# A change to a kernel

A Trainium2 kernel in raw Bass. Each change is traced through the code before it is run; then its result is given, and at the end why.

## The inputs

From the reference program:

~~~python
kernel_name = 'mk_gnn_preln_d4_gnn_r8_9f9e7b'
~~~

The reference program's inputs, by name, type and shape:

~~~text
x: float32 [512, 512]
src: int32 [16384]
dst: int32 [16384]
L0_gnn_Wq: float32 [512, 512]
L0_gnn_bq: float32 [512]
L0_gnn_Wk: float32 [512, 512]
L0_gnn_bk: float32 [512]
L0_gnn_Wv: float32 [512, 512]
L0_gnn_bv: float32 [512]
L0_gnn_Wo: float32 [512, 512]
L0_gnn_bo: float32 [512]
L0_gnn_W1: float32 [512, 1024]
L0_gnn_b1: float32 [1024]
L0_gnn_W2: float32 [1024, 512]
L0_gnn_b2: float32 [512]
L0_gnn_g1: float32 [512]
L0_gnn_be1: float32 [512]
L0_gnn_g2: float32 [512]
L0_gnn_be2: float32 [512]
L1_gnn_wc: float32 [512, 512]
L1_gnn_wn: float32 [512, 512]
L1_gnn_bias: float32 [512]
L2_gnn_gate_W: float32 [512, 4]
L2_gnn_gate_b: float32 [4]
L2_gnn_Wl: float32 [4, 2, 512, 512]
L2_gnn_bl: float32 [4, 2, 512]
L2_gnn_Wr: float32 [4, 2, 512, 512]
L3_gnn_W: float32 [512, 512]
L3_gnn_b: float32 [512]
~~~

## The kernel

This version passes the check below. Parts that the changes do not touch are left out, as marked.

~~~python
from contextlib import ExitStack
import numpy as np
import concourse.bass as bass
from concourse import mybir
from concourse.alu_op_type import AluOpType as ALU
ACT = mybir.ActivationFunctionType
F32 = mybir.dt.float32
F32R = mybir.dt.float32r
F16 = mybir.dt.float16
BF16 = mybir.dt.bfloat16
I32 = mybir.dt.int32
AX_X = mybir.AxisListType.X
P = 128
EPS = 1e-5
TOP_K = 2
def build(nc, d, out):
    N, D = d["x"].shape
    E = d["src"].shape[0]
    NT = N // P
    DT = D // P
    FT = 2 * D // P
    CH = E // P
    HEADS = 8
    HD = D // HEADS
    PAIRS = HEADS // 2
    EXPERTS = d["L2_gnn_gate_W"].shape[1]
    SCALE = float(HD) ** -0.5
    HN = N // 2
    STEPS = 2 * NT
    DIRECT = 2
    HALF = N // 2
    DIGIT = 3
    ONE = 127 - 9
    UN = 8
    UW = 4
    ACT_CHUNKS = 4
    RING = 32
    SEGMENTS = CH // RING
    FAR = 2.0 ** 100
    W_SCALE = 2.0 ** (127 - ONE)
    assert N == D == 512 and NT == DT == 4 and HD == 64 and CH % RING == 0 and RING % UN == 0
    at = [-(-nc.sbuf_base // 32) * 32]
    def region(size):
        start = at[0]
        at[0] += size
        return start
    def place(name, shape, dt, offset):
        return nc.alloc_sbuf_tensor_at(name, shape, dt, offset=offset)
    MAT = NT * D * 4
    rW, rX, rH, rT, rCT, rQK, rVZ, rEP, rM = (region(k * MAT) for k in (6, 1, 1, 2, 2, 4, 4, 3, 1))
    rB, rBL, rS = region(4 * D * 4), region(2 * D * 4), region(2048 + 1280)
    stage = [place(f"w_stage{i}", [P, 4, D], F32, rW + i * MAT) for i in range(2)]
    w_hi = [place(f"w_hi{i}", [P, 4, D], F32R, rW + (2 + i) * MAT) for i in range(2)]
    w_lo = [place(f"w_lo{i}", [P, 4, D], F32R, rW + (4 + i) * MAT) for i in range(2)]
    x_sb = place("x_sb", [P, NT, D], F32, rX)
    h_sb = place("h_sb", [P, NT, D], F32, rH)
    w_q = place("w_q", [P, 4, D], F32, rW + 2 * MAT)
    w_k = place("w_k", [P, 4, D], F32, rW + 3 * MAT)
    w_o = place("w_o", [P, 4, D], F32, rW + 5 * MAT)
    w_v = place("w_v", [P, 4, D], F32, rT + MAT)
    T_sb = place("T_sb", [P, DT, N], F32, rT)
    att_sb = place("att_sb", [P, DT, N], F32, rT)
    T_hi = place("T_hi", [P, DT, N], F32R, rT)
    T_lo = place("T_lo", [P, DT, N], F32R, rT + MAT)
    ct_hi = place("ct_hi", [P, NT, N], F32R, rCT)
    ct_lo = place("ct_lo", [P, NT, N], F32R, rCT + MAT)
    loop_hi = place("loop_hi", [P, NT, N], F32R, rCT)
    loop_lo = place("loop_lo", [P, NT, N], F32, rCT + MAT)
    q_sb = place("q_sb", [P, PAIRS, N], F32, rQK)
    k_sb = place("k_sb", [P, PAIRS, N], F32, rQK + MAT)
    v_sb = place("v_sb", [P, NT, D], F32, rQK + 2 * MAT)
# ... lines 72 to 79 left out
    E_BUFS = 4
# ... lines 81 to 119 left out
    def little(name, shape, dt=F32):
        start = small[0]
        size = int(np.prod(shape[1:])) * (2 if dt == BF16 else 4)
        small[0] += -(-size // 32) * 32
        return place(name, shape, dt, start)
# ... lines 125 to 160 left out
    assert at[0] <= nc.sbuf_usable_end, (at[0], nc.sbuf_usable_end)
    def matrix(a, rows=slice(0, D), cols=slice(0, D)):
        return a[rows, cols].rearrange("(t p) n -> p t n", p=P)
    w1, w2 = d["L0_gnn_W1"], d["L0_gnn_W2"]
# ... lines 165 to 167 left out
    FIRST_EXPERT = len(units)
# ... lines 169 to 172 left out
    (W1A, W1B, W2A, W2B, WN, WC) = range(FIRST_EXPERT)
    W_LAST = len(units) - 1
# ... lines 175 to 180 left out
    def ln_no(k, t):
        return ln_order.index((k, t)) + 1
    out_order = [(k, t) for k in (LN0, LN3, LN4, LN5) for t in range(NT)]
    def ln_out_no(k, t):
        return out_order.index((k, t)) + 1
    T0, T1, T3, T4 = range(4)
    WHOLE = 1
    C_ROWS = (2, 3, 0, 1)
    def tr_no(k, t):
        return NT * k + t + 1
    def split_no(k, t):
        return NT * (k - T1) + t + 1
    ctx = ExitStack()
    with ctx:
        ps = ctx.enter_context(nc.psum_tensor("ps", [P, 8, 512], F32))
        def sem(name):
            return ctx.enter_context(nc.semaphore(name))
# ... lines 198 to 203 left out
        raw_in = {n: sem(f"w{n}_in") for n in "qkvo"}
# ... lines 205 to 237 left out
        q_done, q_made = sem("q_done"), sem("q_made")
        k_done, k_made = sem("k_done"), sem("k_made")
        v_done, v_made = sem("v_done"), sem("v_made")
        ones_made = sem("ones_made")
        zero_made = sem("zero_made")
        diag_made = sem("diag_made")
        coarse_made, max_read = sem("coarse_made"), sem("max_read")
        score_done, max_done, centred = sem("score_done"), sem("max_done"), sem("centred")
        exp_done, prob_done = sem("exp_done"), sem("prob_done")
        pv_done = sem("pv_done")
        att_made = sem("att_made")
        bo_added, b2_added, be2_added, bias1_added = sem("bo_added"), sem("b2_added"), sem("be2_added"), [sem(f"bias1_added{t}") for t in range(NT)]
        wo_done = sem("wo_done")
        c_tr, c_hi_made, c_lo_tr, c_lo_made = sem("c_tr"), sem("c_hi_made"), sem("c_lo_tr"), sem("c_lo_made")
        ff_done, ff_hi_made, ff_lo_made = sem("ff_done"), sem("ff_hi_made"), sem("ff_lo_made")
        w2_half_done, w2_done = sem("w2_half_done"), sem("w2_done")
        y2_read = sem("y2_read")
        beta_done, beta_hi_made, beta_lo_made = sem("beta_done"), sem("beta_hi_made"), sem("beta_lo_made")
        alpha_done, alpha_added = sem("alpha_done"), sem("alpha_added")
        gamma_done, x2_made = sem("gamma_done"), sem("x2_made")
# ... lines 258 to 282 left out
        for e in range(EXPERTS):
            w_spent += [(done, 4 * (e + 1)) for done in (hid_half_done, hid_done, z_done, own_done)]
        def w_free(u, first):
            if u < 2:
                return first
            if u == WN:
                return pv_done, 2 * STEPS
            return w_spent[u - 4] if u == WN + 2 else w_spent[u - 2]
        def home(u):
            return 2 if u == WN else u % 2
        def k_bank(j):
            return (4, 5, 6, 0)[j]
        def v_bank(t):
            return (2, 3, 1, 0)[t]
        def f32(t):
            return t.bitcast(F32)
        SLOT_BANK = (4, 6, 2)
        def slot_bank(i, g):
            return SLOT_BANK[(2 * i + g) % 3]
        def score_of(i, h):
            half = h // 2 % 2
            return ps[:, slot_bank(i, h // 4) + h % 2, half * HN:(half + 1) * HN]
        def group_scores(i, g):
            bank = slot_bank(i, g)
            return ps[:, bank:bank + 2, :].rearrange("p b (w n) -> p w b n", w=2)
        def wo_bank(t):
            return (6, 7, 4, 5)[t]
        def last_bank(t, half):
            return 0 if half == 1 else 4 + t
        def attended():
            return ps[:, 0:2, :].rearrange("p b (w n) -> p (b w) n", w=2)
        def probabilities(engine, i, heads):
            e = e_bufs[i % E_BUFS][:, heads]
            return engine.tensor_tensor(e, e, rsum[:, i % 2:i % 2 + 1, :].to_broadcast(list(e.shape)), ALU.mult)
        @block.sync
        def _(sp):
            for t in range(NT):
                sp.dma_start(x_sb[:, t, :], d["x"][t * P:(t + 1) * P, :]).then_inc(x_in[t], 16)
            sp.dma_start(w_q[:], matrix(d["L0_gnn_Wq"])).then_inc(raw_in["q"], 16)
            row_free = {B3: (v_made, NT)}
            def load_row(i):
                name, slot = rows_in[i]
                if i in row_free:
                    sp.wait_ge(*row_free[i])
                sp.dma_start(row[slot][:], d[name].unsqueeze(0).to_broadcast([P, D])).then_inc(row_in[slot], 16)
            def load_bl(e):
                if e >= 2:
                    sp.wait_ge(own_made, NT * (e - 1))
                sp.dma_start(row_bl[e % 2][:], d["L2_gnn_bl"][e, 1].unsqueeze(0).to_broadcast([P, D]))\
                  .then_inc(bl_in[e % 2], 16)
            def load_columns():
                with nc.allow_non_contiguous_dma("small per-partition vectors"):
                    for dst, src in ((bq, d["L0_gnn_bq"].rearrange("(j p) -> p j", p=P)),
                                     (bk, d["L0_gnn_bk"].rearrange("(j p) -> p j", p=P)),
                                     (b1[:], d["L0_gnn_b1"].rearrange("(j p) -> p j", p=P)),
                                     (gate_w[:], d["L2_gnn_gate_W"].rearrange("(t p) e -> p t e", p=P)),
                                     (gate_b[:], d["L2_gnn_gate_b"].unsqueeze(0).to_broadcast([P, EXPERTS]))):
                        sp.dma_start(dst, src).then_inc(cols_in, 16)
                    for e in range(EXPERTS):
                        sp.dma_start(bl0[:, e, :], d["L2_gnn_bl"][e, 0].rearrange("(j p) -> p j", p=P))\
                           .then_inc(cols_in, 16)
            sp.dma_start(w_k[:], matrix(d["L0_gnn_Wk"])).then_inc(raw_in["k"], 16)
            load_columns()
            sp.dma_start(w_v[:], matrix(d["L0_gnn_Wv"])).then_inc(raw_in["v"], 16)
            for i in (BV, GAMMA1, BETA1):
                load_row(i)
            sp.dma_start(w_o[:], matrix(d["L0_gnn_Wo"])).then_inc(raw_in["o"], 16)
            ahead = {W1B: [GAMMA2], FIRST_EXPERT + 1: [B3]}
            for u, src in enumerate(units):
                if u >= 2:
                    sp.wait_ge(lo_made, u - 1)
                sp.dma_start(stage[u % 2][:], src).then_inc(stage_in[u % 2], 16)
                for i in ahead.get(u, []):
                    load_row(i)
                if u in (WN, WC):
                    load_bl(u - WN)
                if u in (FIRST_EXPERT + 9, FIRST_EXPERT + 13):
                    load_bl((u - FIRST_EXPERT - 1) // 4)
            for t in range(NT - 1):
                sp.wait_ge(x4_made, t + 1)
                sp.dma_start(out[t * P:(t + 1) * P, :], x_sb[:, t, :]).then_inc(stored, 16)
            for half in range(2):
                sp.wait_ge(x4_made, NT + half)
                cols = slice(half * HN, (half + 1) * HN)
                sp.dma_start(out[(NT - 1) * P:NT * P, cols], x_sb[:, NT - 1, cols]).then_inc(stored, 16)
            sp.wait_ge(stored, 16 * (NT + 1))
        @block.gpsimd
        def _(gp):
# ... lines 371 to 380 left out
            def split_lo(u):
                gp.wait_ge(hi_made, u + 1)
                gp.wait_ge(*w_free(u, (wo_done, NT)))
                s, h = u % 2, home(u)
                gp.tensor_tensor(w_lo[h][:, 0:2], stage[s][:, 0:2], f32(w_hi[h][:, 0:2]), ALU.subtract)
                gp.tensor_tensor(w_lo[h][:, 2:4], stage[s][:, 2:4], f32(w_hi[h][:, 2:4]), ALU.subtract)\
                  .then_inc(lo_made, 1)
            def split_lo_tile(u, k):
                if k == 0:
                    gp.wait_ge(hi_made, u + 1)
                s = u % 2
                ins = gp.tensor_tensor(w_lo[s][:, k], stage[s][:, k], f32(w_hi[s][:, k]), ALU.subtract)
                if k == DT - 1:
                    ins.then_inc(lo_made, 1)
            def add_bias1(t):
                gp.wait_ge(ln_out, ln_out_no(LN3, t))
                gp.dma_start(x_sb[:, t, :], d["L1_gnn_bias"].unsqueeze(0).to_broadcast([P, D]), accum_op=ALU.add)\
                  .then_inc(bias1_added[t], 16)
            def rstd_of(k):
                for t in range(NT):
                    power(ln_no(k, t))
            def power(n):
                gp.wait_ge(ln_var, n)
                gp.tensor_tensor(rstd[:, n - 1:n], vareps[:, n - 1:n], half_neg, ALU.pow).then_inc(ln_rstd, 1)
            def add_row(name, target, done):
                gp.dma_start(target[:], d[name].unsqueeze(0).unsqueeze(0).to_broadcast([P, NT, D]),
                             accum_op=ALU.add).then_inc(done, 16)
# ... lines 408 to 410 left out
            gp.tensor_copy(inner_dst[:], inner[:, 1, :]).then_inc(edge_cast, 1)
            gp.tensor_copy(edge_m[:], inner[:]).then_inc(onehot_act, 1)
            power(ln_no(LN0, NT - 1))
            gp.wait_ge(part_made, 2)
            gp.tensor_tensor(part_no[:, 1, :], part_no[:, 0, :], part_no[:, 1, :], ALU.add).then_inc(part_made, 1)
            gp.wait_ge(part_made, 3)
            gp.tensor_scalar(edge_w[:].bitcast(I32), part_no[:, 1, :], DIGIT * 2.0 ** 23, ONE * 2.0 ** 23, ALU.mult,
                             ALU.add).then_inc(weight_made, 1)
            gp.wait_ge(total_ask, 1)
            for k in range(DT - 1):
                split_lo_tile(W1A, k)
            gp.wait_ge(sums_made, 1)
            split_lo_tile(W1A, DT - 1)
            gp.wait_ge(ln_out, ln_out_no(LN0, NT - 1))
            add_row("L0_gnn_be2", x_sb, be2_added)
            gp.wait_ge(tr_done, tr_no(T0, NT - 1))
            add_row("L0_gnn_bo", h_sb, bo_added)
            for i in range(1, STEPS):
                e, pairs = e_bufs[i % E_BUFS], pair_sums[i % 2]
                gp.wait_ge(sums_made, max(i - 1, 1))
                for g in range(2):
                    gp.wait_ge(exp_done, 2 * i + g + 1)
                    gp.tensor_tensor(pairs[:, :, 2 * g:2 * g + 2].rearrange("p n h -> p h n"), e[:, 4 * g:4 * g + 2],
                                     e[:, 4 * g + 2:4 * g + 4], ALU.add).then_inc(pairs_made, 1)
            rstd_of(LN1)
            gp.wait_ge(h_ready, NT)
            split_lo(W1B)
            gp.memset(ones[:], 1.0).then_inc(ones_made, 1)
            gp.wait_ge(pow_ask, 1)
            gp.tensor_tensor(isd[:], deg_1[:], half_neg.to_broadcast([P, NT]), ALU.pow).then_inc(pow_made, 1)
            gp.wait_ge(tr_done, tr_no(T1, NT - 1))
            add_row("L0_gnn_b2", h_sb, b2_added)
            split_lo(W2A)
            split_lo(W2B)
# ... lines 445 to 452 left out
            rstd_of(LN4)
            gp.wait_ge(tr_lo, split_no(T4, NT - 1))
            for u in range(FIRST_EXPERT + 1, W_LAST + 1):
                split_lo(u)
            rstd_of(LN5)
        @block.scalar
        def _(act):
            def split_hi(u):
                act.wait_ge(stage_in[u % 2], 16 * (u // 2 + 1))
                act.wait_ge(*w_free(u, ((q_done, DT), (k_done, DT))[u % 2]))
                nc.scalar.activation(w_hi[home(u)][:], stage[u % 2][:], ACT.Copy).then_inc(hi_made, 1)
            def normalise(k, t, dst, src, func):
                n = ln_no(k, t)
                act.wait_ge(ln_scale, ln_out_no(k, t))
                nc.scalar.activation(dst[:, t, :], src[:, t, :], func, scale=rstd[:, n - 1:n],
                                     bias=shift[:, n - 1:n]).then_inc(ln_out, 1)
            def transposed_hi(k, bank, only=None):
                for t in range(NT) if only is None else [only]:
                    act.wait_ge(tr_done, tr_no(k, t))
                    place_of = wo_bank(t) if k == T1 else bank + t
                    nc.scalar.activation(T_hi[:, :, t * P:(t + 1) * P],
                                         ps[:, place_of, :].rearrange("p (k n) -> p k n", k=DT),
                                         ACT.Copy).then_inc(tr_hi, 1)
            act.dma_start(edge_i[:, 0, :], d["src"].rearrange("(p c) -> p c", p=P)).then_inc(edges_in, 16)
            act.dma_start(edge_i[:, 1, :], d["dst"].rearrange("(p c) -> p c", p=P)).then_inc(edges_in, 16)
# ... lines 478 to 492 left out
            def whole_T(t):
                act.wait_ge(tr_done, tr_no(T0, t))
                nc.scalar.activation(T_sb[:, :, t * P:(t + 1) * P], ps[:, t, :].rearrange("p (k n) -> p k n", k=DT),
                                     ACT.Copy).then_inc(T_made, 1)
            for t in range(NT - 1):
                normalise(LN0, t, h_sb, x_sb, ACT.Relu)
# ... lines 499 to 507 left out
            for j in range(PAIRS):
                act.wait_ge(q_done, j + 1)
                nc.scalar.activation(q_sb[:, j, :], ps[:, j, :], ACT.Identity, bias=bq[:, j:j + 1])\
                  .then_inc(q_made, 1)
            packed_one_hots(2 * RING, RING)
            packed_one_hots(3 * RING, RING)
            for j in range(PAIRS):
                act.wait_ge(k_done, j + 1)
                nc.scalar.activation(k_sb[:, j, :], ps[:, k_bank(j), :], ACT.Identity, bias=bk[:, j:j + 1])\
                  .then_inc(k_made, 1)
            split_hi(W1A)
            act.wait_ge(digits_made, 1)
            nc.scalar.activation(ct_hi[:], digits[:], ACT.Copy, accum_out=checked[:, 0:1]).then_inc(ct_hi_made, 1)
            def exponentials(i):
                for g in range(2):
                    if i >= E_BUFS:
                        act.wait_ge(pv_done, 2 * (i - E_BUFS) + g + 1)
                    act.wait_ge(centred, 2 * i + g + 1)
                    heads = e_bufs[i % E_BUFS][:, g * HEADS // 2:(g + 1) * HEADS // 2]
                    nc.scalar.activation(heads.rearrange("p (w b) n -> p w b n", w=2), group_scores(i, g), ACT.Exp,
                                         scale=SCALE).then_inc(exp_done, 1)
            def attended_out(half):
                act.wait_ge(pv_done, 2 * NT * (half + 1))
                nc.scalar.activation(att_sb[:, :, half * HN:(half + 1) * HN], attended(), ACT.Copy)\
                  .then_inc(att_made, 1)
            def coarse_scores(i, g):
                act.wait_ge(score_done, 2 * i + g + 1)
                if i >= 1:
                    act.wait_ge(max_read, i)
                heads = s_bf[:, g * HEADS // 2:(g + 1) * HEADS // 2]
                nc.scalar.activation(heads.rearrange("p (w b) n -> p w b n", w=2), group_scores(i, g), ACT.Copy)\
                  .then_inc(coarse_made, 1)
            coarse_scores(0, 0)
            for i in range(STEPS):
                exponentials(i)
                if i == 0:
                    coarse_scores(1, 0)
                if DIRECT <= i + 1 < STEPS:
                    coarse_scores(i + 1, 1)
                if i == NT + 2:
                    attended_out(0)
                if i + 2 < STEPS:
                    coarse_scores(i + 2, 0)
            attended_out(1)
            for t in range(NT // 2):
                transposed_hi(T1, None, t)
            for n, s in enumerate(C_ROWS):
                act.wait_ge(c_tr, n + 1)
                nc.scalar.activation(c_hi[:, s, :], ps[:, s, :], ACT.Copy).then_inc(c_hi_made, 1)
            for t in range(NT // 2, NT):
                transposed_hi(T1, None, t)
            split_hi(W1B)
            for j in range(FT):
# ... lines 561 to 567 left out
            for t in range(NT):
                normalise(LN3, t, h_sb, x_sb, ACT.Relu)
                if t == 0:
# ... lines 571 to 573 left out
                    act.wait_ge(deg_done, 1)
                    nc.scalar.activation(inv_in_row[:], ps[:, 6, :], ACT.Copy).then_inc(deg_made, 1)
                transposed_hi(T3, 4, t)
                if t == NT - 2:
                    split_hi(WC)
            for t in range(NT):
                act.wait_ge(beta_done, t + 1)
                nc.scalar.activation(R_hi[:, t, :], ps[:, t, :], ACT.Copy).then_inc(beta_hi_made, 1)
            split_hi(FIRST_EXPERT)
            split_hi(FIRST_EXPERT + 1)
            for t in range(NT):
                normalise(LN4, t, h_sb, x_sb, ACT.Relu)
                act.wait_ge(ln_out, ln_out_no(LN4, t))
                nc.scalar.activation(R4_hi[:, t, :], h_sb[:, t, :], ACT.Copy).then_inc(hr_hi_made, 1)
                if t >= 1:
                    transposed_hi(T4, 0, t - 1)
            transposed_hi(T4, 0, NT - 1)
            for j in range(DT):
                act.wait_ge(agg_sum, j + 1)
                nc.scalar.activation(agg_hi[:, j, :], tmp[:, j, :], ACT.Copy).then_inc(agg_hi_made, 1)
                if j == 0:
                    act.wait_ge(gate_rows_done, 1)
# ... lines 596 to 599 left out
            for e in range(EXPERTS):
# ... lines 601 to 607 left out
                for t in range(NT):
                    act.wait_ge(z_done, NT * e + t + 1)
                    nc.scalar.activation(z_hi[:, t, :], ps[:, 4 + t, :], ACT.Copy).then_inc(z_hi_made, 1)
                split_hi(u + 4)
                if e == 0:
                    nc.scalar.activation(loop_hi[:], f32(c_hi[:]), ACT.Copy).then_inc(loop_copied, 1)
                if e == EXPERTS - 1:
                    act.wait_ge(bl_in[e % 2], 16 * (e // 2 + 1))
                    for t in range(NT):
                        act.wait_ge(x3_made, NT * e)
                        nc.scalar.activation(part[:, t, :], row_bl[e % 2][:], ACT.Copy, scale=gate[:, t, e:e + 1])                          .then_inc(bl_gated, 1)
                    break
                for t in range(NT):
# ... lines 621 to 627 left out
            for t in range(NT):
                nc.scalar.activation(tmp[:, t, :], row[b3_slot][:], ACT.Copy, scale=reach[:, t:t + 1])                  .then_inc(bias_row_made, 1)
            for t in range(NT):
                normalise(LN5, t, h_sb, x_sb, ACT.Relu)
                if t >= WHOLE:
                    act.wait_ge(ln_out, ln_out_no(LN5, t))
                    nc.scalar.activation(R_hi[:, t, :], h_sb[:, t, :], ACT.Copy).then_inc(last_hi_made, 1)
            for j in range(DT):
                act.wait_ge(mix_done, j + 1)
                nc.scalar.activation(agg_hi[:, j, :], ps[:, j, :], ACT.Copy).then_inc(mix_hi_made, 1)
        @block.vector
        def _(v):
            order = [0]
            def link(ins):
                order[0] += 1
                ins.then_inc(dve, 1)
                v.wait_ge(dve, order[0])
            def norm_stats(k, t, src):
                n = ln_no(k, t)
                link(nc.vector.bn_stats(stats[:], src[:, t, :]))
                link(nc.vector.bn_aggr(moments[:, n - 1, :], stats[:]))
                nc.vector.tensor_scalar(vareps[:, n - 1:n], moments[:, n - 1, 1:2], EPS,
                                        deg_1[:, t:t + 1] if k == LN5 else None, ALU.add,
                                        ALU.mult if k == LN5 else ALU.bypass).then_inc(ln_var, 1)
            def norm_shift(k, t):
                n = ln_no(k, t)
                v.wait_ge(ln_rstd, n)
                nc.vector.scalar_tensor_tensor(shift[:, n - 1:n], moments[:, n - 1, 0:1], -1.0, rstd[:, n - 1:n],
                                               ALU.mult, ALU.mult).then_inc(ln_scale, 1)
            def norm_scaled(k, t, gain, goal, base):
                n = ln_no(k, t)
                link(nc.vector.scalar_tensor_tensor(h_sb[:, t, :], h_sb[:, t, :], moments[:, n - 1, 0:1], gain[:],
                                                    ALU.subtract, ALU.mult))
                v.wait_ge(ln_rstd, n)
                return nc.vector.scalar_tensor_tensor(goal, h_sb[:, t, :], rstd[:, n - 1:n], base, ALU.mult, ALU.add)
            def wait_row(i):
                slot = rows_in[i][1]
                v.wait_ge(row_in[slot], 16 * (1 + sum(s == slot for _, s in rows_in[:i])))
                return row[slot]
            def transposed_lo(k, bank, t):
                v.wait_ge(tr_hi, split_no(k, t))
                cols = slice(t * P, (t + 1) * P)
                place_of = wo_bank(t) if k == T1 else bank + t
                nc.vector.tensor_tensor(T_lo[:, :, cols], ps[:, place_of, :].rearrange("p (k n) -> p k n", k=DT),
                                        f32(T_hi[:, :, cols]), ALU.subtract).then_inc(tr_lo, 1)
# ... lines 673 to 739 left out
                def whole_one_hots(s, c):
                    nc.vector.tensor_scalar(all_dst[:, s, :], iota_n[:], edge_f[:, 1, bass.ds(c, 1)], None,
                                            ALU.is_equal)
                    nc.vector.tensor_scalar(all_src[:, s, :], iota_n[:], edge_f[:, 0, bass.ds(c, 1)], None,
                                            ALU.is_equal).then_inc(all_onehot, 1)
# ... lines 745 to 765 left out
            def values_in(t):
                v.wait_ge(v_done, t + 1)
                nc.vector.tensor_tensor(v_sb[:, t, :], ps[:, v_bank(t), :], bv_row[:], ALU.add).then_inc(v_made, 1)
            values_in(0)
            def maxima(i):
                if i >= 1:
                    v.wait_ge(max_done, i)
                if i < DIRECT:
                    v.wait_ge(coarse_made, i + 1)
                    v.wait_ge(score_done, 2 * (i + 1))
                    nc.vector.tensor_tensor(s_max[:].rearrange("p (w b) n -> p w b n", w=2),
                                            s_bf[:, 0:4].rearrange("p (w b) n -> p w b n", w=2), group_scores(i, 1),
                                            ALU.max).then_inc(max_read, 1)
                else:
                    v.wait_ge(coarse_made, 2 * i)
                    nc.vector.tensor_tensor(s_max[:], s_bf[:, 0:4], s_bf[:, 4:8], ALU.max).then_inc(max_read, 1)
                v.wait_ge(max_read, i + 1)
                link(nc.vector.tensor_tensor(s_max[:, 0:2], s_max[:, 0:2], s_max[:, 2:4], ALU.max))
                if i >= 1:
                    v.wait_ge(centred, 2 * i)
                nc.vector.tensor_tensor(m_bf[:], s_max[:, 0], s_max[:, 1], ALU.max).then_inc(max_done, 1)
            maxima(0)
            values_in(1)
            def head_sum(i):
                e, r = e_bufs[i % E_BUFS], rsum[:, i % 2, :]
                if i == 0:
                    v.wait_ge(exp_done, 1)
                    nc.vector.tensor_tensor(half_sum[:, 0:2], e[:, 0:2], e[:, 2:4], ALU.add).then_inc(first_half, 1)
                    v.wait_ge(exp_done, 2)
                    link(nc.vector.tensor_tensor(half_sum[:, 2:4], e[:, 4:6], e[:, 6:8], ALU.add))
                    v.wait_ge(first_half, 1)
                    link(nc.vector.tensor_tensor(half_sum[:, 0:2], half_sum[:, 0:2], half_sum[:, 2:4], ALU.add))
                    nc.vector.tensor_tensor(r, half_sum[:, 0], half_sum[:, 1], ALU.add).then_inc(sums_made, 1)
                else:
                    v.wait_ge(pairs_made, 2 * i)
                    nc.vector.tensor_reduce(r, pair_sums[i % 2][:], AX_X, ALU.add).then_inc(sums_made, 1)
            def head_inverse(i):
                r = rsum[:, i % 2, :]
                v.wait_ge(sums_made, i + 1)
                nc.vector.reciprocal(r, r).then_inc(rinv_made, 1)
            def normalised(i):
                v.wait_ge(rinv_made, i + 1)
                if i < STEPS - 1:
                    probabilities(nc.vector, i, slice(0, HEADS)).then_inc(prob_done, 2)
                else:
                    probabilities(nc.vector, i, slice(0, HEADS // 2)).then_inc(prob_done, 1)
                    probabilities(nc.vector, i, slice(HEADS // 2, HEADS)).then_inc(prob_done, 1)
            head_sum(0)
            maxima(1)
            values_in(2)
            head_inverse(0)
            normalised(0)
            maxima(2)
            head_sum(1)
            values_in(3)
            head_inverse(1)
            for i in range(2, STEPS):
                if i + 1 < STEPS:
                    maxima(i + 1)
                normalised(i - 1)
                head_sum(i)
                head_inverse(i)
            normalised(STEPS - 1)
            g1_row, be1_row = wait_row(GAMMA1), wait_row(BETA1)
            def h1_start(t):
                v.wait_ge(wo_done, t + 1)
                v.wait_ge(bo_added, 16)
                link(nc.vector.tensor_tensor(h_sb[:, t, :], ps[:, wo_bank(t), :], h_sb[:, t, :], ALU.add))
                norm_stats(LN1, t, h_sb)
            def h1_finish(t):
                norm_scaled(LN1, t, g1_row, h_sb[:, t, :], be1_row[:]).then_inc(h_ready, 1)
            h1_start(0)
            h1_start(1)
            h1_finish(0)
            h1_finish(1)
            h1_start(2)
            transposed_lo(T1, None, 0)
            transposed_lo(T1, None, 1)
            h1_finish(2)
            h1_start(3)
            h1_finish(3)
            transposed_lo(T1, None, 2)
            transposed_lo(T1, None, 3)
            v.wait_ge(c_hi_made, NT)
            link(nc.vector.tensor_reduce(out_deg[:], f32(c_hi[:]), AX_X, ALU.add))
            for j in range(DT):
                v.wait_ge(ff_hi_made, j + 1)
                link(nc.vector.tensor_scalar(tmp[:, j, :], ps[:, j, :], b1[:, j:j + 1], 0.0, ALU.add, ALU.max))
                nc.vector.tensor_tensor(ff_lo[:, j, :], tmp[:, j, :], f32(ff_hi[:, j, :]),
                                        ALU.subtract).then_inc(ff_lo_made, 1)
            v.wait_ge(ff_lo_made, DT)
            for j in range(DT, FT):
                v.wait_ge(ff_hi_made, j + 1)
                link(nc.vector.tensor_scalar(tmp[:, j - DT, :], ps[:, j, :], b1[:, j:j + 1], 0.0, ALU.add, ALU.max))
                nc.vector.tensor_tensor(ff_lo[:, j, :], tmp[:, j - DT, :], f32(ff_hi[:, j, :]),
                                        ALU.subtract).then_inc(ff_lo_made, 1)
            with v.If(slow > 0):
                v.wait_ge(c_lo_tr, NT)
# ... lines 864 to 874 left out
            link(nc.vector.tensor_copy(isd_2[:, :, 0], isd[:]))
            nc.vector.tensor_tensor(isd_2[:, :, 1], isd[:], f32(isd_2[:, :, 0]), ALU.subtract).then_inc(isd_split, 1)
            v.wait_ge(ff_lo_made, FT)
            for t in range(NT):
# ... lines 879 to 881 left out
            def x1_finish(t):
                v.wait_ge(be2_added, 16)
                link(norm_scaled(LN2, t, g2_row, x_sb[:, t, :], x_sb[:, t, :]))
                norm_stats(LN3, t, x_sb)
# ... lines 886 to 909 left out
            link(nc.vector.tensor_copy(gw_hi, gate_w[:]))
            nc.vector.tensor_tensor(gw_lo, gate_w[:], f32(gw_hi), ALU.subtract).then_inc(gate_split, 1)
            nc.vector.tensor_tensor(fold[:], ident[:, 0:EXPERTS], ident[:, EXPERTS:2 * EXPERTS], ALU.add)              .then_inc(gate_split, 1)
            v.wait_ge(reach_out, 1)
# ... lines 914 to 922 left out
            def row_lo(t):
                v.wait_ge(hr_hi_made, t + 1)
                nc.vector.tensor_tensor(R4_lo[:, t, :], h_sb[:, t, :], f32(R4_hi[:, t, :]), ALU.subtract)\
                  .then_inc(hr_lo_made, 1)
# ... lines 927 to 946 left out
            def over_experts(a):
                return a[:].unsqueeze(2).to_broadcast([P, NT, EXPERTS])
# ... lines 949 to 968 left out
            def near_part(e, t):
                v.wait_ge(bl_gated, t + 1)
                v.wait_ge(near_done, NT * e + t + 1)
                nc.vector.scalar_tensor_tensor(part[:, t, :], ps[:, t, :], inv_gate[:, t:t + 1], part[:, t, :],
                                               ALU.mult, ALU.add).then_inc(near_added, 1)
            def last_own(e, t):
                v.wait_ge(own_done, NT * e + t + 1)
                v.wait_ge(near_added, t + 1)
                nc.vector.scalar_tensor_tensor(part[:, t, :], ps[:, 4 + t, :], gate[:, t, e:e + 1], part[:, t, :],
                                               ALU.mult, ALU.add).then_inc(expert_sum, 1)
# ... lines 979 to 1042 left out
            def last_row_lo(t):
                v.wait_ge(last_hi_made, t - WHOLE + 1)
                nc.vector.tensor_tensor(R_lo[:, t, :], h_sb[:, t, :], f32(R_hi[:, t, :]), ALU.subtract)\
                  .then_inc(last_lo_made, 1)
# ... lines 1047 to 1057 left out
            def finish(n, t, cols=slice(0, D), half=None):
                v.wait_ge(last_done, n)
                v.wait_ge(bias_row_made, t + 1)
                nc.vector.scalar_tensor_tensor(tmp[:, t, cols], ps[:, last_bank(t, half), cols], isd[:, t:t + 1],
                                               tmp[:, t, cols], ALU.mult, ALU.add).then_inc(last_sum, 1)
                v.wait_ge(last_sum, n)
                v.wait_ge(nan_added, t + 1)
                nc.vector.scalar_tensor_tensor(x_sb[:, t, cols], tmp[:, t, cols], 0.0, x_sb[:, t, cols], ALU.max,
                                               ALU.add).then_inc(x4_made, 1)
# ... lines 1067 to 1071 left out
        def _(pe):
            def mm3(goal, a_hi, a_lo, b_hi, b_lo, start, stop, **kw):
                nc.tensor.matmul(goal, a_hi, b_hi, start=start, stop=False, **kw)
                nc.tensor.matmul(goal, a_hi, b_lo, start=False, stop=False, **kw)
                return nc.tensor.matmul(goal, a_lo, b_hi, start=False, stop=stop, **kw)
            def weights(u):
                pe.wait_ge(lo_made, u + 1)
                return w_hi[home(u)], w_lo[home(u)]
            def col(t):
                return slice(t * P, (t + 1) * P)
            def transposes(bank, t):
                for j in range(DT):
                    last = nc.tensor.transpose(ps[:, bank, col(j)], h_sb[:, t, col(j)], ident[:])
                last.then_inc(tr_done, 1)
            def rows_tile(bank, t, w, done):
                for k in range(DT):
                    last = mm3(ps[:, bank, :], T_hi[:, k, col(t)], T_lo[:, k, col(t)], w[0][:, k, :],
                               w[1][:, k, :], k == 0, k == DT - 1)
                last.then_inc(done, 1)
            def sums_over_edges(bank, counts_hi, counts_lo, r_hi, r_lo, ready, value, together, done):
                def products(k, t):
                    goal = ps[:, bank + t, :]
                    nc.tensor.matmul(goal, counts_hi[:, k, col(t)], r_hi[:, k, :], start=k == 0, stop=False)
                    return nc.tensor.matmul(goal, counts_hi[:, k, col(t)], r_lo[:, k, :], start=False,
                                            stop=k == NT - 1)
# ... lines 1097 to 1112 left out
            def count_groups(first, count):
                for g in range(first, first + count):
                    pe.wait_ge(onehot, g + 1)
                    pe.wait_ge(onehot_act, g + 2)
                    for s in range(g * UN % RING, g * UN % RING + UN):
                        last = nc.tensor.matmul(ps[:, 7, 0:HALF], one_dst[:, s, :], one_src[:, s, :],
                                                start=False, stop=False, skip_group_check=True)
                    last.then_inc(onehot_used, 1)
            def plain_rows_tile(bank, t, src, w, done, steps=(0, 1, 2, 3)):
                for k in steps:
                    last = nc.tensor.matmul(ps[:, bank, :], src[:, k, col(t)], w[:, k, :], start=k == 0,
                                            stop=k == DT - 1)
                if k == DT - 1:
                    last.then_inc(done, 1)
            def values_part(t, *steps):
                plain_rows_tile(v_bank(t), t, T_sb, w_v, v_done, steps)
            def plain_columns_tile(bank, j, w, done):
                for k in range(DT):
                    last = nc.tensor.matmul(ps[:, bank, :], w[:, k, col(j)], T_sb[:, k, :], start=k == 0,
                                            stop=k == DT - 1)
                last.then_inc(done, 1)
            def blank(count):
                for _ in range(count):
                    nc.tensor.matmul(ps[:, 7, :], zeros[:, 0:P], zeros[:], start=True, stop=False,
                                     skip_group_check=True)
# ... lines 1138 to 1144 left out
            pe.wait_ge(T_made, NT)
            pe.wait_ge(raw_in["q"], 16)
            groups = 0
            for j, ready in enumerate((1, 1, 2, 2)):
                plain_columns_tile(j, j, w_q, q_done)
                count_groups(groups, ready)
                groups += ready
            pe.wait_ge(raw_in["k"], 16)
            for j, ready in enumerate((2, 2, 3, 3)):
                if k_bank(j) == 0:
# ... lines 1155 to 1158 left out
            pe.wait_ge(q_made, PAIRS)
            pe.wait_ge(raw_in["v"], 16)
            values_part(0, 0, 1, 2, 3)
            values_part(1, 0)
# ... lines 1163 to 1169 left out
                def count(slot, value, start):
                    pe.wait_ge(all_onehot, value)
                    for t in range(NT):
                        last = nc.tensor.matmul(ps[:, 4 + t, :], all_dst[:, slot, col(t)], all_src[:, slot, :],
                                                start=start, stop=False, skip_group_check=True)
                    last.then_inc(all_used, 1)
# ... lines 1176 to 1181 left out
            def twice(a):
                return a.unsqueeze(1).to_broadcast([P, 2, HN])
            def scores(i, g):
# ... lines 1185 to 1189 left out
                elif n > 2:
                    pe.wait_ge(exp_done, n - 2)
                q = slice(half * HN, (half + 1) * HN)
                for b in range(2):
# ... lines 1194 to 1200 left out
            def centre(i, g):
                pe.wait_ge(max_done, i + 1)
                for b in range(2):
                    last = nc.tensor.matmul(ps[:, slot_bank(i, g) + b, :], neg_ident[:], twice(m_bf[:]), start=False,
                                            stop=True, skip_group_check=True)
                last.then_inc(centred, 1)
            def values(i, part_no):
                mt = i % NT
                if i == 0:
                    pe.wait_ge(v_made, NT)
                if i == NT:
                    pe.wait_ge(att_made, 1)
                pe.wait_ge(prob_done, 2 * i + part_no + 1)
                for h in range(4 * part_no, 4 * part_no + 4):
                    rows = slice(HD * (h % 2), HD * (h % 2 + 1))
                    goal = ps[rows, h // 4, (h // 2 % 2) * HN:(h // 2 % 2 + 1) * HN]
                    last = nc.tensor.matmul(goal, v_sb[:, mt, h * HD:(h + 1) * HD], e_bufs[i % E_BUFS][:, h, :],
                                            start=mt == 0 and h % 4 < 2, stop=mt == NT - 1 and h % 4 >= 2,
                                            skip_group_check=True)
                last.then_inc(pv_done, 1)
            scores(0, 0)
            scores(0, 1)
# ... lines 1223 to 1237 left out
                if i + 2 < STEPS:
                    scores(i + 2, 0)
                if i == 0:
                    values_part(2, 2, 3)
                    values_part(3, 0)
                if i == 1:
                    values_part(3, 2, 3)
            values(STEPS - 3, 0)
            values(STEPS - 3, 1)
            pe.wait_ge(raw_in["o"], 16)
            plain_rows_tile(wo_bank(0), 0, att_sb, w_o, wo_done)
            plain_rows_tile(wo_bank(1), 1, att_sb, w_o, wo_done)
            values(STEPS - 2, 0)
            values(STEPS - 2, 1)
            def count_transposes(src, bank, s, done):
                for t in range(NT):
                    last = nc.tensor.transpose(ps[:, bank, col(t)], f32(src[:, t, col(s)]), ident[:])
                last.then_inc(done, 1)
            pe.wait_ge(exp_done, 2 * STEPS)
            values(STEPS - 1, 0)
            values(STEPS - 1, 1)
            for s in C_ROWS[:2]:
                count_transposes(ct_hi, s, s, c_tr)
            pe.wait_ge(att_made, 2)
            plain_rows_tile(wo_bank(2), 2, att_sb, w_o, wo_done)
            for t in range(NT // 2):
                pe.wait_ge(h_ready, t + 1)
                transposes(wo_bank(t), t)
            for s in C_ROWS[2:]:
                count_transposes(ct_hi, s, s, c_tr)
            plain_rows_tile(wo_bank(3), 3, att_sb, w_o, wo_done)
            pe.wait_ge(c_hi_made, NT)
            hi, lo = weights(W1A)
            for half in range(2):
                pe.wait_ge(tr_lo, split_no(T1, 2 * half + 1))
                n = slice(half * HN, (half + 1) * HN)
                for j in range(DT):
                    if half == 0 and j >= 2:
                        pe.wait_ge(h_ready, j + 1)
                        transposes(wo_bank(j), j)
# ... lines 1278 to 1312 left out
            def reached(t, counts, k, **kw):
                return nc.tensor.matmul(ps[:, 7, 2 * t:2 * t + 2], counts[:, k, col(t)], isd_2[:, k, :], **kw)
# ... lines 1315 to 1427 left out
                def own_rows(bank):
                    hi, lo = weights(FIRST_EXPERT + 4 * e + 3)
                    for t in range(NT):
                        for k in range(DT):
                            last = mm3(ps[:, bank + t, :], hid_hi[:, k, col(t)], hid_lo[:, k, col(t)], hi[:, k, :],
                                       lo[:, k, :], k == 0, k == DT - 1)
                        last.then_inc(own_done, 1)
# ... lines 1435 to 1471 left out
            def last_rows(t, j, half=None):
                pe.wait_ge(mix_lo_made, j + 1)
                n = slice(0, D) if half is None else slice(half * HN, (half + 1) * HN)
                return mm3(ps[:, last_bank(t, half), n], agg_hi[:, j, col(t)], agg_lo[:, j, col(t)], hi[:, j, n],
                           lo[:, j, n], j == 0, j == DT - 1)
# ... lines 1477 to 1486 left out
_INS = ["x", "src", "dst",
# ... lines 1488 to 1491 left out
def kernel(**inputs):
# ... lines 1493 to 1496 left out
    for name in _INS:
        a = np.ascontiguousarray(inputs[name])
        arrays[f"in_{name}"] = a
        d[name] = nc.dram_tensor(f"in_{name}", a.shape, mybir.dt.from_np(a.dtype), kind="ExternalInput").ap()
    out = nc.dram_tensor("out", arrays["in_x"].shape, F32, kind="ExternalOutput").ap()
# ... lines 1502 to 1505 left out
~~~

## The check

Each version is built for the chip and then run in the instruction-level simulator with its race detector on. The run must end, and the outputs must be finite and agree with the reference within bounds. A version can fail by a data race, a semaphore race, a deadlock, NaN or inf, wrong values, a read of memory that it has not written, or a refusal by the build. The simulator fills memory that was never written with NaN and refuses most reads of bytes that still belong to an earlier tile.

## Change 1, to the kernel above

~~~diff
--- before.py
+++ after.py
@@ -57,9 +57,10 @@
     w_q = place("w_q", [P, 4, D], F32, rW + 2 * MAT)
     w_k = place("w_k", [P, 4, D], F32, rW + 3 * MAT)
     w_o = place("w_o", [P, 4, D], F32, rW + 5 * MAT)
+    wo_hi = place("wo_hi", [P, 4, D], F32R, rW + 3 * MAT)
+    wo_lo = place("wo_lo", [P, 4, D], F32R, rW + 5 * MAT)
     w_v = place("w_v", [P, 4, D], F32, rT + MAT)
     T_sb = place("T_sb", [P, DT, N], F32, rT)
-    att_sb = place("att_sb", [P, DT, N], F32, rT)
     T_hi = place("T_hi", [P, DT, N], F32R, rT)
     T_lo = place("T_lo", [P, DT, N], F32R, rT + MAT)
     ct_hi = place("ct_hi", [P, NT, N], F32R, rCT)
@@ -245,7 +246,8 @@
         score_done, max_done, centred = sem("score_done"), sem("max_done"), sem("centred")
         exp_done, prob_done = sem("exp_done"), sem("prob_done")
         pv_done = sem("pv_done")
-        att_made = sem("att_made")
+        att_made, att_lo_made = sem("att_made"), sem("att_lo_made")
+        wo_hi_made, wo_lo_made = sem("wo_hi_made"), sem("wo_lo_made")
         bo_added, b2_added, be2_added, bias1_added = sem("bo_added"), sem("b2_added"), sem("be2_added"), [sem(f"bias1_added{t}") for t in range(NT)]
         wo_done = sem("wo_done")
         c_tr, c_hi_made, c_lo_tr, c_lo_made = sem("c_tr"), sem("c_hi_made"), sem("c_lo_tr"), sem("c_lo_made")
@@ -309,8 +311,9 @@
             return (6, 7, 4, 5)[t]
         def last_bank(t, half):
             return 0 if half == 1 else 4 + t
-        def attended():
-            return ps[:, 0:2, :].rearrange("p b (w n) -> p (b w) n", w=2)
+        def attended(t):
+            n = slice(t % 2 * P, (t % 2 + 1) * P)
+            return ps[:, 0:2, :].rearrange("p b (w n) -> p (b w) n", w=2)[:, :, n]
         def probabilities(engine, i, heads):
             e = e_bufs[i % E_BUFS][:, heads]
             return engine.tensor_tensor(e, e, rsum[:, i % 2:i % 2 + 1, :].to_broadcast(list(e.shape)), ALU.mult)
@@ -417,10 +420,13 @@
             gp.tensor_scalar(edge_w[:].bitcast(I32), part_no[:, 1, :], DIGIT * 2.0 ** 23, ONE * 2.0 ** 23, ALU.mult,
                              ALU.add).then_inc(weight_made, 1)
             gp.wait_ge(total_ask, 1)
+            gp.wait_ge(wo_hi_made, 1)
+            def wo_lo_tile(k):
+                gp.tensor_tensor(wo_lo[:, k], w_o[:, k], f32(wo_hi[:, k]), ALU.subtract).then_inc(wo_lo_made, 1)
             for k in range(DT - 1):
-                split_lo_tile(W1A, k)
+                wo_lo_tile(k)
             gp.wait_ge(sums_made, 1)
-            split_lo_tile(W1A, DT - 1)
+            wo_lo_tile(DT - 1)
             gp.wait_ge(ln_out, ln_out_no(LN0, NT - 1))
             add_row("L0_gnn_be2", x_sb, be2_added)
             gp.wait_ge(tr_done, tr_no(T0, NT - 1))
@@ -432,6 +438,10 @@
                     gp.wait_ge(exp_done, 2 * i + g + 1)
                     gp.tensor_tensor(pairs[:, :, 2 * g:2 * g + 2].rearrange("p n h -> p h n"), e[:, 4 * g:4 * g + 2],
                                      e[:, 4 * g + 2:4 * g + 4], ALU.add).then_inc(pairs_made, 1)
+            for k in range(DT):
+                if k % 2 == 0:
+                    gp.wait_ge(prob_done, 2 * (STEPS - 2) - 2 + k)
+                split_lo_tile(W1A, k)
             rstd_of(LN1)
             gp.wait_ge(h_ready, NT)
             split_lo(W1B)
@@ -459,7 +469,7 @@
         def _(act):
             def split_hi(u):
                 act.wait_ge(stage_in[u % 2], 16 * (u // 2 + 1))
-                act.wait_ge(*w_free(u, ((q_done, DT), (k_done, DT))[u % 2]))
+                act.wait_ge(*w_free(u, ((q_done, DT), (wo_done, NT))[u % 2]))
                 nc.scalar.activation(w_hi[home(u)][:], stage[u % 2][:], ACT.Copy).then_inc(hi_made, 1)
             def normalise(k, t, dst, src, func):
                 n = ln_no(k, t)
@@ -515,7 +525,9 @@
                 act.wait_ge(k_done, j + 1)
                 nc.scalar.activation(k_sb[:, j, :], ps[:, k_bank(j), :], ACT.Identity, bias=bk[:, j:j + 1])\
                   .then_inc(k_made, 1)
-            split_hi(W1A)
+            act.wait_ge(raw_in["o"], 16)
+            act.wait_ge(k_done, DT)
+            nc.scalar.activation(wo_hi[:], w_o[:], ACT.Copy).then_inc(wo_hi_made, 1)
             act.wait_ge(digits_made, 1)
             nc.scalar.activation(ct_hi[:], digits[:], ACT.Copy, accum_out=checked[:, 0:1]).then_inc(ct_hi_made, 1)
             def exponentials(i):
@@ -526,10 +538,9 @@
                     heads = e_bufs[i % E_BUFS][:, g * HEADS // 2:(g + 1) * HEADS // 2]
                     nc.scalar.activation(heads.rearrange("p (w b) n -> p w b n", w=2), group_scores(i, g), ACT.Exp,
                                          scale=SCALE).then_inc(exp_done, 1)
-            def attended_out(half):
-                act.wait_ge(pv_done, 2 * NT * (half + 1))
-                nc.scalar.activation(att_sb[:, :, half * HN:(half + 1) * HN], attended(), ACT.Copy)\
-                  .then_inc(att_made, 1)
+            def attended_out(t):
+                act.wait_ge(pv_done, 2 * NT * (t // 2 + 1))
+                nc.scalar.activation(T_hi[:, :, t * P:(t + 1) * P], attended(t), ACT.Copy).then_inc(att_made, 1)
             def coarse_scores(i, g):
                 act.wait_ge(score_done, 2 * i + g + 1)
                 if i >= 1:
@@ -542,13 +553,16 @@
                 exponentials(i)
                 if i == 0:
                     coarse_scores(1, 0)
+                    split_hi(W1A)
                 if DIRECT <= i + 1 < STEPS:
                     coarse_scores(i + 1, 1)
                 if i == NT + 2:
                     attended_out(0)
+                    attended_out(1)
                 if i + 2 < STEPS:
                     coarse_scores(i + 2, 0)
-            attended_out(1)
+            attended_out(2)
+            attended_out(3)
             for t in range(NT // 2):
                 transposed_hi(T1, None, t)
             for n, s in enumerate(C_ROWS):
@@ -799,6 +813,11 @@
                 else:
                     v.wait_ge(pairs_made, 2 * i)
                     nc.vector.tensor_reduce(r, pair_sums[i % 2][:], AX_X, ALU.add).then_inc(sums_made, 1)
+            def attended_lo(t):
+                cols = slice(t * P, (t + 1) * P)
+                v.wait_ge(att_made, 2 * (t // 2 + 1))
+                nc.vector.tensor_tensor(T_lo[:, :, cols], attended(t), f32(T_hi[:, :, cols]), ALU.subtract)\
+                  .then_inc(att_lo_made, 1)
             def head_inverse(i):
                 r = rsum[:, i % 2, :]
                 v.wait_ge(sums_made, i + 1)
@@ -822,6 +841,9 @@
             for i in range(2, STEPS):
                 if i + 1 < STEPS:
                     maxima(i + 1)
+                if i == STEPS - 2:
+                    attended_lo(0)
+                    attended_lo(1)
                 normalised(i - 1)
                 head_sum(i)
                 head_inverse(i)
@@ -836,6 +858,8 @@
                 norm_scaled(LN1, t, g1_row, h_sb[:, t, :], be1_row[:]).then_inc(h_ready, 1)
             h1_start(0)
             h1_start(1)
+            attended_lo(2)
+            attended_lo(3)
             h1_finish(0)
             h1_finish(1)
             h1_start(2)
@@ -1209,7 +1233,7 @@
                 if i == 0:
                     pe.wait_ge(v_made, NT)
                 if i == NT:
-                    pe.wait_ge(att_made, 1)
+                    pe.wait_ge(att_lo_made, NT // 2)
                 pe.wait_ge(prob_done, 2 * i + part_no + 1)
                 for h in range(4 * part_no, 4 * part_no + 4):
                     rows = slice(HD * (h % 2), HD * (h % 2 + 1))
@@ -1244,9 +1268,20 @@
                     values_part(3, 2, 3)
             values(STEPS - 3, 0)
             values(STEPS - 3, 1)
-            pe.wait_ge(raw_in["o"], 16)
-            plain_rows_tile(wo_bank(0), 0, att_sb, w_o, wo_done)
-            plain_rows_tile(wo_bank(1), 1, att_sb, w_o, wo_done)
+            pe.wait_ge(wo_lo_made, DT)
+            pe.wait_ge(exp_done, 2 * STEPS - 2)
+            def wo_rows(t):
+                bank = ps[:, wo_bank(t), :]
+                pe.wait_ge(att_made, t + 1)
+                for k in range(DT):
+                    nc.tensor.matmul(bank, T_hi[:, k, col(t)], wo_hi[:, k, :], start=k == 0, stop=False)
+                    nc.tensor.matmul(bank, T_hi[:, k, col(t)], wo_lo[:, k, :], start=False, stop=False)
+                pe.wait_ge(att_lo_made, t + 1)
+                for k in range(DT):
+                    last = nc.tensor.matmul(bank, T_lo[:, k, col(t)], wo_hi[:, k, :], start=False, stop=k == DT - 1)
+                last.then_inc(wo_done, 1)
+            wo_rows(0)
+            wo_rows(1)
             values(STEPS - 2, 0)
             values(STEPS - 2, 1)
             def count_transposes(src, bank, s, done):
@@ -1258,14 +1293,13 @@
             values(STEPS - 1, 1)
             for s in C_ROWS[:2]:
                 count_transposes(ct_hi, s, s, c_tr)
-            pe.wait_ge(att_made, 2)
-            plain_rows_tile(wo_bank(2), 2, att_sb, w_o, wo_done)
+            wo_rows(2)
             for t in range(NT // 2):
                 pe.wait_ge(h_ready, t + 1)
                 transposes(wo_bank(t), t)
             for s in C_ROWS[2:]:
                 count_transposes(ct_hi, s, s, c_tr)
-            plain_rows_tile(wo_bank(3), 3, att_sb, w_o, wo_done)
+            wo_rows(3)
             pe.wait_ge(c_hi_made, NT)
             hi, lo = weights(W1A)
             for half in range(2):
~~~

### Trace

1. Hunks in order.
- Names: `wo_hi` (F32R, rW+3·MAT) and `wo_lo` (F32R, rW+5·MAT) added; `att_sb` removed.
- Semaphores: `att_lo_made`, `wo_hi_made`, `wo_lo_made` added.
- `attended(t)`: 128 columns of each 256-column half of banks 0 and 1.
- gpsimd: makes `wo_lo` where it made W1A's low part; W1A's low part moves behind the pair loop, paced by `prob_done`.
- scalar: `split_hi` for u=1 waits `wo_done`; `wo_hi` copy added; `split_hi(W1A)` moves to i=0 of the loop; `attended_out(t)` writes `T_hi`, four times.
- vector: `attended_lo(t)` writes `T_lo`; 0 and 1 at i=6, 2 and 3 behind `h1_start(1)`.
- PE: `values(4,·)` waits `att_lo_made` 2; `wo_rows(t)` replaces the plain output product, in banks 6, 7, 4, 5.

2. Shapes. `ps[:, 0:2, :]` viewed as (b w) n has strides 512 and 256, so b and w merge into 4 blocks with step 256. `attended(0)` is [128, 4, 128], columns 0:128 of each block; `attended(3)` is columns 128:256 of the second half's values. The destination `T_hi[:, :, 384:512]` has the same shape. A head h lands in block h//2, rows 64·(h%2), so block k holds features 128k to 128k+127, which is how `w_o` is laid out. The values match the removed `att_sb`, now split.

3. Is `wo_hi` written over a live `w_k`? Both are at rW+3·MAT, as is `w_hi[1]`. ACT has `act.wait_ge(k_done, DT)`, so all four key products are finished. The source is guarded by `act.wait_ge(raw_in["o"], 16)`, and SP issues that load with no wait that leads back to ACT. The later overwrite by `split_hi(W1B)` waits `(wo_done, NT)`, 4, the last reader.

4. `wo_lo` shares its bytes with `w_o` and is made in place: element k,n is read and written at one address by one elementwise instruction, with no shift. ACT's read of `w_o` is complete by `gp.wait_ge(wo_hi_made, 1)`. PE waits `wo_lo_made` 4, which also implies `wo_hi`. `w_lo[1]` lies there too; `split_lo(W1B)` waits `w_free(1, (wo_done, NT))`. Both SBUF operands are legal on GpSimd.

5. Could gpsimd block at `wo_hi_made`? It formerly waited `hi_made` 1, from the same place in ACT's stream. The new copy depends on the `o` load and `k_done`, the latter already required by the four `k_sb` copies in front of it. `wo_lo_tile(3)` waits `sums_made` 1 as the old tile did. No cycle here.

6. W1A. `split_hi(0)` waits `stage_in[0]` 16 and `q_done` 4, both satisfiable by i=0. gpsimd's tiles wait `prob_done` 2·6−2 = 10 for k=0, 12 for k=2; DVE gives 2 per step, so 10 after `normalised(4)` and 12 after `normalised(5)`. Neither needs the W1A part. `lo_made` still reaches 1 before W1B, in unit order. SP's unit 2 waits `lo_made` 1 and is just later, so stage[0] stays intact until the subtraction. Rows GAMMA1 and BETA1 are loaded ahead of the units.

7. Is there a deadlock at step 4 of attention? PE stops at `att_lo_made` 2 before `values(4, 0)`. `attended_lo(0)` stands behind `maxima(7)` on DVE. That one needs `max_done` 7, `coarse_made` 14 and `centred` 14. On ACT, `coarse_scores(7,1)` is increment 14 (i=0 leaves 3, and each trip i ends its g=1 copy at 2(i+1)), and stands before `attended_out(0)` at i=6. The old wait `att_made` 1 therefore already required `exponentials(6)`, which needs `centred` 14, and `coarse_scores(7,1)`, which needs `score_done` 16. So PE must emit `centre(6,1)` and `scores(7,1)` before `values(4, 0)`, though its loop header is left out. DVE's extra inputs are earlier: `normalised(4)`, and `head_sum(5)` from `pairs_made` 10. The order holds.

8. Does DVE's wait hold up ACT? `attended_lo(0)` needs `att_made` 2, from `pv_done` 8, i.e. `values(3,1)`, needing `prob_done` 8, given at i=4. `exponentials(7)` needs at most `pv_done` 8. gpsimd needs `sums_made` 6 and `exp_done`. All are upstream.

9. Bank collision on 0 and 1. The Trainium skill's PSUM page says that two different engines on one bank and quadrant collide, reads against reads included. `attended_lo(0)` and (1) wait `att_made` 2, after both ACT reads; 2 and 3 wait 4. After (1), ACT goes to score banks. PE's next write there is `values(4)`, behind both DVE reads. In the second half, `attended_out(2)` waits `pv_done` 16. PE then writes banks 2 and 3 in `C_ROWS[:2]`, and banks 0 and 1 in `C_ROWS[2:]` only after `h_ready` 2. `h1_finish` is behind `attended_lo(3)` on DVE's strict FIFO, and `whole_one_hots` already signals two ops by the second. ACT's reads are covered since `attended_lo(2)` waited `att_made` 4. Ordered.

10. Banks 6 and 7 for `wo_rows(0)` and (1). Score number n = 2i+g uses slot n%3: n=13 is banks 6,7, n=14 is 2,3, n=15 is 4,5. `exp_done` 14 covers n=13. Banks 4 and 5 come after `exp_done` 16. Each group has `start` on its first matmul and no other matmul in its bank; `values(6)` uses 0 and 1 after both groups end.

11. `T_hi` overwrites `T_sb`, and `T_lo` overwrites `w_v`. `attended_out(0)` follows `pv_done` 8, long past all value projections in PE order. DVE's `values_in(3)` waited `v_done` 4. Later `transposed_hi(T1, 0)` needs `tr_done`, emitted behind `wo_rows(0)` to (2); columns 2 and 3 behind `wo_rows(3)`. DVE's own reads of `T_hi` precede the `h_ready` those transposes wait for. Who else lives in rT+MAT or rW+3·MAT during attention (the fourth e buffer, `all_dst`) is left out in kernel lines, and not guessed.

12. Tail. `h1_start(0)` and (1) need `wo_done` 2, which uses `att_lo_made` 2 from the loop. `attended_lo(2)`, (3) then need `att_made` 4, from `values(7)`, fed by `normalised(7)` earlier on DVE. `wo_rows(2)` needs `att_lo_made` 3, then `h1_finish` gives `h_ready` 2, `h1_start(2)` takes `wo_done` 3. ACT's `transposed_hi(T1,0)` follows `attended_out(3)`. `wo_rows(3)` gives 4 for `h1_start(3)`. No cycle.

13. Numerics: hi·hi + hi·lo + lo·hi, the form of `mm3`; the dropped lo·lo term is tiny. ScalarE and VectorE read PSUM legally and write SBUF.

14. Nothing printed fails. The riskiest new access is DVE's late read of banks 0 and 1, closed by `pe.wait_ge(att_lo_made, NT // 2)` in the first half and `pe.wait_ge(h_ready, t + 1)` in the second. Left over is a hidden alias in the reused regions. The forecast is a pass.

Verdict before the run: it passes the check (chance of passing: 83 in 100).

### Result

The version passed the check.

## Why change 1 passed

A near version failed with a data race:

~~~text
PsumBankConflict: PSUM bank conflict (core 0): DVE READ(ps) and the earlier Activation READ(ps) both use PSUM bank 0, partitions 0-31, and nothing orders them: the earlier instruction is Activation instruction #131 and engine DVE is only synchronized with Activation instructions through #130.
Prior Instruction I-797 : ACT Activation wait:S[pv_done]>=8 out=[dt.float32r@T_hi_64_set+128:[[2048, 128], [512, 4], [1, 128]]] in=[dt.float32@ps_set+128:[[4096, 128], [256, 4], [1, 128]], 0, 1, 0] func=ActivationFunctionType.Copy  update:S[att_made]++1
[cut]
~~~

From that version to this one:

~~~diff
--- before.py
+++ after.py
@@ -816,5 +816,5 @@
             def attended_lo(t):
                 cols = slice(t * P, (t + 1) * P)
-                v.wait_ge(att_made, t + 1)
+                v.wait_ge(att_made, 2 * (t // 2 + 1))
                 nc.vector.tensor_tensor(T_lo[:, :, cols], attended(t), f32(T_hi[:, :, cols]), ALU.subtract)\
                   .then_inc(att_lo_made, 1)
~~~

The easiest place to break is PSUM banks 0 and 1. `attended(t)` takes 128 columns out of each 256-column half of both banks for every `t`, so the DVE subtraction for tile 0 shares its banks with ACT's copy for tile 1, although the columns differ. The deciding rule is on the Trainium skill's PSUM page: two engines may not use one bank and quadrant at once, reads against reads included. The message applies the same rule.

`v.wait_ge(att_made, 2 * (t // 2 + 1))` keeps it right. Tiles 0 and 1 wait for 2, tiles 2 and 3 for 4, so both ACT reads of a half end before DVE's first.

The near version waited `t + 1`. For tile 0 that is 1, met by the first copy alone. The message shows this: DVE is synchronized through Activation #130, while #131, which waits `pv_done` >= 8 and writes `T_hi` from column 128, also reads bank 0 and is not ordered before the DVE read. Only that wait differs.

PE's next writes there are held by `pe.wait_ge(att_lo_made, NT // 2)` in the first half. In the second, `pe.wait_ge(h_ready, t + 1)` holds them, because `h1_finish` follows `attended_lo(3)` on DVE. On a chip the near version risks `PSUM_COLLISION` and wrong reads (not run).

The trace in hindsight. The forecast was right. Step 9 decided it: it named read against read in banks 0 and 1 and closed it with `att_made` 2 and 4, the values that the near version lacked for tiles 0 and 2. Step 7 rests partly on the left-out PE loop header, and step 11 leaves other tenants of the reused regions open. The pass settles both doubts for the simulator on the paths that this run took: the run ends, and no unordered alias is reported.

To carry over. When a PSUM evacuation is split into column tiles read by both ACT and DVE, check that DVE's read is ordered against every ACT read of the same banks, not just against that of the tile whose data it needs.
